# A change to a kernel

A Trainium2 kernel in Tile for eight cores. Each change is traced through the code before it is run; then its result is given, and at the end why.

## The inputs

From the reference program:

~~~python
kernel_name = 'mk_flamingo_gated_d1_seqx_r4_5b9086'
~~~

The reference program's inputs, by name, type and shape, before any split over the cores:

~~~text
x: bfloat16 [4, 512, 256]
ctx_1024: bfloat16 [4, 512, 256]
g_xattn: bfloat16 [1]
g_ffn: bfloat16 [1]
L0_xattn_Wq: bfloat16 [256, 256]
L0_xattn_bq: bfloat16 [256]
L0_xattn_Wk: bfloat16 [256, 256]
L0_xattn_bk: bfloat16 [256]
L0_xattn_Wv: bfloat16 [256, 256]
L0_xattn_bv: bfloat16 [256]
L0_xattn_Wo: bfloat16 [256, 256]
L0_xattn_bo: bfloat16 [256]
L0_ffn_q_node_w: bfloat16 [15, 256]
L0_ffn_q_node_b: bfloat16 [15]
L0_ffn_q_w1: bfloat16 [16, 256, 64]
L0_ffn_q_b1: bfloat16 [16, 64]
L0_ffn_q_w2: bfloat16 [16, 64, 256]
L0_ffn_q_b2: bfloat16 [16, 256]
L0_ffn_k_node_w: bfloat16 [15, 256]
L0_ffn_k_node_b: bfloat16 [15]
L0_ffn_k_w1: bfloat16 [16, 256, 64]
L0_ffn_k_b1: bfloat16 [16, 64]
L0_ffn_k_w2: bfloat16 [16, 64, 256]
L0_ffn_k_b2: bfloat16 [16, 256]
L0_ffn_v_node_w: bfloat16 [15, 256]
L0_ffn_v_node_b: bfloat16 [15]
L0_ffn_v_w1: bfloat16 [16, 256, 64]
L0_ffn_v_b1: bfloat16 [16, 64]
L0_ffn_v_w2: bfloat16 [16, 64, 256]
L0_ffn_v_b2: bfloat16 [16, 256]
~~~

## The kernel

This version passes the check below.

~~~python
import ml_dtypes
import numpy as np
import concourse.bass as bass
from concourse import mybir
from concourse.kernels.custom_comms.operand import DstId, get_peer_info, remote_transfer
from concourse.libnrt import PhysicalAddress, logical_to_physical_core_id
F32 = mybir.dt.float32
F16 = mybir.dt.float16
BF = mybir.dt.bfloat16
ACT = mybir.ActivationFunctionType
ALU = mybir.AluOpType
AX = mybir.AxisListType
BIG = 2.0**100
NODE_POS = {"k": 0, "v": 32, "q": 64}
def input_shard_spec():
    b = ("core_a", "core_b")
    return {"x": (b, None, None), "ctx_1024": (b, None, None)}
def _tree_matrix():
    rows = np.zeros((16, 16), np.float32)
    for leaf in range(16):
        node = leaf + 15
        rights = 0
        while node > 0:
            parent = (node - 1) // 2
            right = node == 2 * parent + 2
            rows[parent, leaf] = 1.0 if right else -1.0
            rights += int(right)
            node = parent
        rows[15, leaf] = -rights
    return rows
def kernel(tc, ins, outs):
    nc = tc.nc
    out = outs[0]
    PE, V, S, G, SP = nc.tensor, nc.vector, nc.scalar, nc.gpsimd, nc.sync
    tree = _tree_matrix()
    bf = ml_dtypes.bfloat16
    def u16(m):
        return np.ascontiguousarray(m).view(np.uint16).reshape(128, -1)
    rm = np.zeros((128, 2), np.float32)
    for h in range(8):
        rm[16 * h : 16 * h + 16, h % 2] = 1.0
    c1 = np.concatenate([u16(np.eye(128).astype(bf)), u16(np.eye(128, dtype=np.float16)), u16(rm)], axis=1)
    c_1 = nc.inline_tensor(c1.view(bf), name="c_1")
    pl = np.zeros((128, 96), np.float16)
    nb = np.zeros((128, 2), bf)
    pm = np.zeros((96, 1024), bf)
    for n in NODE_POS.values():
        pl[n : n + 16, n : n + 16] = tree
        pl[n + 15, n + 16] = 1.0
        nb[n + 15] = 1.0
        pm[n : n + 16] = np.repeat(np.eye(16), 64, axis=1) * -BIG
    c2 = np.zeros((2, 128, 418), np.uint16)
    for p in range(2):
        mt = (np.arange(128)[:, None] <= 2 * np.arange(64)[None, :] + p).astype(bf)
        c2[p] = np.concatenate([u16(mt), u16(pl), u16(nb), u16(np.eye(128, dtype=np.float32))], axis=1)
    c_2 = nc.inline_tensor(c2.view(bf), name="c_2")
    c_pm = nc.inline_tensor(pm, name="c_pm")
    par = nc.sync.snap(nc.sync.partition_id() % 2)
    para = nc.scalar.snap(nc.scalar.partition_id() % 2)
    with (
        tc.sbuf_pool(name="w", bufs=1) as W,
        tc.sbuf_pool(name="wk", bufs=2) as WK,
        tc.psum_pool(name="ps", bufs=3) as PS,
        tc.psum_pool(name="st", bufs=2) as ST,
        tc.psum_pool(name="po", bufs=1) as PO,
    ):
        kvpeer = W.tile([128, 2, 2, 256], F16, name="kvpeer")
        every = W.tile([128, 2, 8, 256], BF, name="every")
        def sb(shape, dt, name, src=None):
            t = W.tile(shape, dt, name=name)
            if src is not None:
                SP.dma_start(out=t[:], in_=src)
            return t
        wraw = {}
        def loadw(n):
            wraw[n] = sb([128, 2, 256], BF, n + "_raw", ins["L0_xattn_" + n].rearrange("(t p) d -> p t d", p=128))
        cs1 = sb([128, 260], BF, "cs1", c_1[:, :])
        idbf = cs1[:, 0:128]
        id16 = cs1[:, 128:256].bitcast(F16)
        rowm = cs1[:, 256:260].bitcast(F32)
        x_sb = sb([128, 2, 256], BF, "x_sb")
        xv = ins["x"].rearrange("b (t q two) d -> two b q t d", t=2, two=2)
        S.dma_start(out=x_sb[:], in_=xv[bass.ds(para, 1), 0])
        loadw("Wq")
        ctx_sb = sb([128, 4, 256], BF, "ctx_sb", ins["ctx_1024"][0].rearrange("(t p) d -> p t d", p=128))
        loadw("Wk")
        loadw("Wv")
        bcb = W.tile([128, 4], BF, name="bcb")
        SP.dma_start(out=bcb[:, 0:2], in_=ins["L0_xattn_bq"].rearrange("(t p) -> p t", p=128))
        SP.dma_start(out=bcb[:, 2:4], in_=ins["L0_xattn_bk"].rearrange("(t p) -> p t", p=128))
        warm = W.tile([128, 2], F32, name="warm")
        V.memset(warm[:], 0.0)
        S.activation(warm[:, 0:1], warm[:, 1:2], ACT.Exp)
        bvb = sb([128, 256], BF, "bvb", ins["L0_xattn_bv"][:].unsqueeze(0).to_broadcast([128, 256]))
        gg = W.tile([128, 2], BF, name="gg")
        SP.dma_start(out=gg[:, 0:1], in_=ins["g_xattn"][:].unsqueeze(0).to_broadcast([128, 1]))
        SP.dma_start(out=gg[:, 1:2], in_=ins["g_ffn"][:].unsqueeze(0).to_broadcast([128, 1]))
        bob = sb([128, 256], BF, "bob", ins["L0_xattn_bo"][:].unsqueeze(0).to_broadcast([128, 256]))
        cs2 = sb([128, 418], BF, "cs2")
        SP.dma_start(out=cs2[:], in_=c_2[bass.ds(par, 1)][0])
        maskT = cs2[:, 0:64]
        pleaf = cs2[0:96, 64:160].bitcast(F16)
        nbc = cs2[0:96, 160:161]
        id32 = cs2[:, 162:418].bitcast(F32)
        V.memset(every[:], 0.0)
        loadw("Wo")
        nw_raw = W.tile([96, 256], BF, name="nw_raw")
        V.memset(nw_raw[:], 0.0)
        for n, o in NODE_POS.items():
            SP.dma_start(out=nbc[o : o + 15, :], in_=ins[f"L0_ffn_{n}_node_b"][:].unsqueeze(1))
            SP.dma_start(out=nw_raw[o : o + 15, :], in_=ins[f"L0_ffn_{n}_node_w"][:, :])
        pm_s = sb([96, 1024], BF, "pm_s", c_pm[:, :])
        b2_s = W.tile([96, 3, 256], BF, name="b2_s")
        V.memset(b2_s[:], 0.0)
        w1, w2, w1raw = {}, {}, {}
        for i, (n, o) in enumerate(NODE_POS.items()):
            w1r = sb([128, 16, 128], BF, "w1r" + n, ins[f"L0_ffn_{n}_w1"].rearrange("l (p e) h -> p l (e h)", e=2))
            w1[n] = W.tile([128, 2, 16, 64], BF, name="w1" + n)
            w1raw[n] = w1r
            SP.dma_start(out=pm_s[o + 16 : o + 17, :], in_=ins[f"L0_ffn_{n}_b1"].rearrange("l h -> (l h)").unsqueeze(0))
            SP.dma_start(out=b2_s[o : o + 16, i, :], in_=ins[f"L0_ffn_{n}_b2"][:, :])
            w2[n] = sb([128, 8, 256], BF, "w2" + n, ins[f"L0_ffn_{n}_w2"].rearrange("(m l) h o -> (l h) m o", l=2))
        phalf = W.tile([128, 2], F32, name="phalf")
        G.memset(phalf[:], -0.5)
        PT = [W.tile([128, 2 * t + 2, 16, 128], BF, name=f"PT{t}") for t in range(2)]
        for t in range(2):
            G.memset(PT[t][:, 2 * t + 1, :, 0:64], 0.0)
        V16 = W.tile([128, 4, 16, 17], F16, name="V16")
        G.memset(V16[:, :, :, 16:17], 1.0)
        nsel = W.tile([96, 2, 3, 128], F16, name="nsel")
        G.memset(nsel[:], 0.0)
        def ps(dt=F32, n=512):
            return PS.tile([128, n], dt, tag="m", name="m")
        wT = {}
        def transw(n, copy):
            p = ps(BF, 1024)
            for dc in range(2):
                for oc in range(2):
                    PE.transpose(p[:, dc * 256 + oc * 128 : dc * 256 + (oc + 1) * 128], wraw[n][:, oc, dc * 128 : (dc + 1) * 128], idbf[:])
            wT[n] = W.tile([128, 2, 256], BF, name=n + "_T")
            copy(wT[n][:], p[:, 0:512].rearrange("p (a b) -> p a b", a=2))
        def layernorm(src, dst, t):
            st = WK.tile([128, 6], F32, name="st")
            ag = WK.tile([128, 2], F32, name="ag")
            rs = WK.tile([128, 1], F32, name="rs")
            V.bn_stats(st[:], src[:, t, :])
            V.bn_aggr(ag[:], st[:])
            V.tensor_scalar(rs[:], ag[:, 1:2], 1e-5, None, op0=ALU.add)
            G.tensor_tensor(rs[:], rs[:], phalf[:, 0:1], op=ALU.pow)
            V.tensor_scalar(dst[:, t, :], src[:, t, :], ag[:, 0:1], rs[:, 0:1], op0=ALU.subtract, op1=ALU.mult)
        xn = W.tile([128, 2, 256], F16, name="xn")
        xst = W.tile([128, 2, 6], F32, name="xst")
        xag = W.tile([128, 2, 2], F32, name="xag")
        xrs = W.tile([128, 2], F32, name="xrs")
        bcol = W.tile([128, 4], F32, name="bcol")
        bqm = W.tile([128, 2, 2], F32, name="bqm")
        xnT = W.tile([128, 2, 256], F16, name="xnT")
        Q32 = W.tile([128, 2, 2, 256], F16, name="Q32")
        ctxT = W.tile([128, 2, 512], BF, name="ctxT")
        KT = W.tile([128, 2, 512], F16, name="KT")
        tg = W.tile([128, 2], F32, name="tg")
        xb = W.tile([128, 2, 256], F32, name="xb")
        nbn = W.tile([96, 1], F32, name="nbn")
        def arrange(n):
            G.tensor_copy(w1[n][:], w1raw[n].rearrange("p l (e h) -> p e l h", e=2))
        def x_norm():
            for t in range(2):
                V.bn_stats(xst[:, t], x_sb[:, t, :])
                V.bn_aggr(xag[:, t], xst[:, t])
            V.tensor_scalar(xrs[:], xag[:, :, 1], 1e-5, None, op0=ALU.add)
            G.tensor_tensor(xrs[:], xrs[:], phalf[:], op=ALU.pow)
        def x_apply(t):
            V.tensor_scalar(xn[:, t, :], x_sb[:, t, :], xag[:, t, 0:1], xrs[:, t : t + 1], op0=ALU.subtract, op1=ALU.mult)
        def ctx_transpose():
            for dc in range(2):
                p = ps(BF, 1024)
                for t in range(4):
                    PE.transpose(p[:, t * 128 : (t + 1) * 128], ctx_sb[:, t, dc * 128 : (dc + 1) * 128], idbf[:])
                S.copy(ctxT[:, dc], p[:, 0:512])
        def keys(half):
            hs = slice(half * 256, half * 256 + 256)
            for g in range(2):
                p = ps()
                for dc in range(2):
                    PE.matmul(p[:, 0:256], lhsT=wT["Wk"][:, dc, g * 128 : (g + 1) * 128], rhs=ctxT[:, dc, hs], start=dc == 0, stop=dc == 1)
                S.activation(KT[:, g, hs], p[:, 0:256], ACT.Identity, bias=bcol[:, 2 + g : 3 + g])
        def queries():
            p = ps(F16, 1024)
            for dc in range(2):
                for t in range(2):
                    PE.transpose(p[:, dc * 256 + t * 128 : dc * 256 + (t + 1) * 128], xn[:, t, dc * 128 : (dc + 1) * 128], id16[:])
            V.tensor_copy(xnT[:], p[:, 0:512].rearrange("p (a b) -> p a b", a=2))
            for g in range(2):
                p = ps()
                for dc in range(2):
                    PE.matmul(p[:, 0:256], lhsT=wT["Wq"][:, dc, g * 128 : (g + 1) * 128], rhs=xnT[:, dc, :], start=dc == 0, stop=dc == 1)
                V.tensor_scalar(Q32[:, g, 0, :], p[:, 0:256], bcol[:, g : g + 1], rowm[:, 0:1], op0=ALU.add, op1=ALU.mult)
                S.activation(Q32[:, g, 1, :], p[:, 0:256], ACT.Identity, bias=bqm[:, 1, g : g + 1], scale=rowm[:, 1:2])
        def vals(kbs):
            for kb in kbs:
                p = ps()
                for dc in range(2):
                    PE.matmul(p[:, 0:256], lhsT=ctxT[:, dc, kb * 128 : (kb + 1) * 128], rhs=wT["Wv"][:, dc, :], start=dc == 0, stop=dc == 1)
                V.tensor_tensor(V16[:, kb, :, 0:16], p[:, 0:256].rearrange("p (h d) -> p h d", h=16), bvb[:].rearrange("p (h d) -> p h d", h=16), op=ALU.add)
        idx = {"k": 0, "v": 1, "q": 2}
        O16 = W.tile([128, 2, 256], F16, name="O16")
        x1 = W.tile([128, 2, 256], F32, name="x1")
        z = W.tile([128, 2, 256], F32, name="z")
        zh = W.tile([128, 2, 2, 128], F16, name="zh")
        zl = W.tile([128, 2, 2, 128], F16, name="zl")
        sel = W.tile([96, 2, 128], F16, name="sel")
        nwT = W.tile([128, 2, 96], BF, name="nwT")
        def out_weights():
            transw("Wo", V.tensor_copy)
            p = ps(BF, 1024)
            nwv = nw_raw.rearrange("n (p e) -> n e p", e=2)
            for e in range(2):
                PE.transpose(p[:, e * 96 : (e + 1) * 96], nwv[:, e, :], idbf[0:96, 0:96])
            V.tensor_copy(nwT[:], p[:, 0:192].rearrange("p (a b) -> p a b", a=2))
        def heads(j):
            r, g, hh = j // 4, j // 2 % 2, j % 2
            return 8 * g + 2 * r + hh
        def attend(t):
            o = PO.tile([128, 16, 17], F32, tag="o", name="o")
            order = [2 * t, 2 * t + 1] + list(range(2 * t))
            for n, kb in enumerate(order):
                q0 = 128 * t if kb < 2 * t + 1 else 128 * t + 64
                w = 128 * (t + 1) - q0
                for a in range(2):
                    s = ST.tile([128, 1024], F32, tag="st", name="st")
                    for g in range(2):
                        for i in range(2):
                            r = 2 * a + i
                            rs = slice(32 * r, 32 * r + 32)
                            c0 = i * 512 + g * 2 * w
                            PE.matmul(s[:, c0 : c0 + 2 * w], lhsT=KT[rs, g, kb * 128 : (kb + 1) * 128], rhs=Q32[rs, g, :, q0 : q0 + w], start=True, stop=True)
                    dst = PT[t][:, kb, 8 * a : 8 * a + 8, 128 - w : 128]
                    src = s.rearrange("p (i x) -> p i x", i=2)[:, :, 0 : 4 * w].rearrange("p i (h q) -> p i h q", h=4)
                    S.activation(dst.rearrange("p (i h) q -> p i h q", i=2), src, ACT.Exp, scale=0.25)
                    if kb >= 2 * t:
                        dd = PT[t][:, kb, 8 * a : 8 * a + 8, (kb - 2 * t) * 64 : (kb - 2 * t) * 64 + 64]
                        V.tensor_tensor(dd, dd, maskT[:].unsqueeze(1).to_broadcast([128, 8, 64]), op=ALU.mult)
                    for j in range(8 * a, 8 * a + 8):
                        PE.matmul(o[:, heads(j), :], lhsT=PT[t][:, kb, j, :], rhs=V16[:, kb, heads(j), :], start=n == 0 and j == 0, stop=n == len(order) - 1 and j == 15, skip_group_check=True)
            rc = WK.tile([128, 16], F32, name="rc")
            V.reciprocal(rc[:], o[:, :, 16])
            V.tensor_tensor(O16[:, t, :].rearrange("p (h d) -> p h d", h=16), o[:, :, 0:16], rc[:].unsqueeze(2).to_broadcast([128, 16, 16]), op=ALU.mult)
        def project(t):
            OT = WK.tile([128, 2, 128], F16, name="OT")
            p = ps(F16, 1024)
            for dc in range(2):
                PE.transpose(p[:, dc * 128 : (dc + 1) * 128], O16[:, t, dc * 128 : (dc + 1) * 128], id16[:])
            V.tensor_copy(OT[:], p[:, 0:256].rearrange("p (a b) -> p a b", a=2))
            yield 2
            p = ps()
            for dc in range(2):
                PE.matmul(p[:, 0:256], lhsT=OT[:, dc, :], rhs=wT["Wo"][:, dc, :], start=dc == 0, stop=dc == 1)
            V.scalar_tensor_tensor(x1[:, t, :], p[:, 0:256], tg[:, 0:1], xb[:, t, :], op0=ALU.mult, op1=ALU.add)
            layernorm(x1, z, t)
            yield 8
            zv = z[:, t, :].rearrange("n (p e) -> n e p", e=2)
            p = ps()
            for e in range(2):
                PE.transpose(p[:, e * 128 : (e + 1) * 128], zv[:, e, :], id32[:])
            pz = p[:, 0:256].rearrange("p (a b) -> p a b", a=2)
            V.tensor_copy(zh[:, t], pz)
            V.tensor_tensor(zl[:, t], pz, zh[:, t], op=ALU.subtract)
            yield 2
            p = ps()
            for e in range(2):
                PE.matmul(p[0:96, 0:128], lhsT=nwT[:, e, :], rhs=zh[:, t, e, :], start=e == 0, stop=False)
            yield 2
            for e in range(2):
                PE.matmul(p[0:96, 0:128], lhsT=nwT[:, e, :], rhs=zl[:, t, e, :], start=False, stop=e == 1)
            bits = WK.tile([96, 128], F16, name="bits")
            V.tensor_scalar(bits[:], p[0:96, 0:128], nbn[:, 0:1], None, op0=ALU.is_ge)
            yield 2
            p = ps()
            PE.matmul(p[0:96, 0:128], lhsT=pleaf[:], rhs=bits[:], start=True, stop=True)
            for n, o in NODE_POS.items():
                V.tensor_scalar(nsel[o : o + 32, t, idx[n], :], p[o : o + 32, 0:128], 0.0, None, op0=ALU.not_equal)
            V.tensor_scalar(sel[:, t, :], p[0:96, 0:128], 0.0, None, op0=ALU.is_equal)
        KV2 = [W.tile([128, 2, 256], F16, name=f"KV2_{t}") for t in range(2)]
        Q2 = W.tile([128, 2, 2, 128], F16, name="Q2")
        evac = [0]
        def relu(dst, src):
            evac[0] += 1
            if evac[0] % 2:
                V.tensor_scalar(dst, src, 0.0, None, op0=ALU.max)
            else:
                S.activation(dst, src, ACT.Relu)
        def fff(n, t):
            i = idx[n]
            hT = WK.tile([128, 8, 128], F16, name="hT", bufs=4)
            hp = ST.tile([128, 1024], F32, tag="st", name="st")
            for half in range(2):
                p = hp[:, half * 512 : (half + 1) * 512]
                for mm in range(4):
                    m = 4 * half + mm
                    sl = p[:, mm * 128 : (mm + 1) * 128]
                    for e in range(2):
                        PE.matmul(sl, lhsT=w1[n][:, e, 2 * m : 2 * m + 2, :].rearrange("p l h -> p (l h)"), rhs=zh[:, t, e, :], start=e == 0, stop=False)
                    PE.matmul(sl, lhsT=pm_s[:, m * 128 : (m + 1) * 128], rhs=nsel[:, t, i, :], start=False, stop=True)
                    if mm == 3:
                        relu(hT[:, 4 * half : 4 * half + 4, :], p.rearrange("p (a b) -> p a b", a=4))
                    yield
            p = ps()
            if n == "v":
                for m in range(8):
                    PE.matmul(p[:, 0:256], lhsT=hT[:, m, :], rhs=w2[n][:, m, :], start=m == 0, stop=False)
                    if m % 2:
                        yield
                PE.matmul(p[:, 0:256], lhsT=sel[:, t, :], rhs=b2_s[:, i, :], start=False, stop=True)
                V.tensor_copy(KV2[t][:, 1, :], p[:, 0:256])
            else:
                for oc in range(2):
                    sl = p[:, oc * 128 : (oc + 1) * 128]
                    for m in range(8):
                        PE.matmul(sl, lhsT=w2[n][:, m, oc * 128 : (oc + 1) * 128], rhs=hT[:, m, :], start=m == 0, stop=False)
                        if m % 4 == 3:
                            yield
                    PE.matmul(sl, lhsT=b2_s[:, i, oc * 128 : (oc + 1) * 128], rhs=sel[:, t, :], start=False, stop=True)
                if n == "k":
                    V.tensor_copy(KV2[t][:, 0, :], p[:, 0:256])
                else:
                    V.tensor_copy(Q2[:, t], p[:, 0:256].rearrange("p (a b) -> p a b", a=2))
        def pipeline(names, t):
            pend = None
            for n in names:
                g = fff(n, t)
                for c in range(8):
                    next(g)
                    yield
                    if pend is not None and c >= 1:
                        if next(pend, "end") == "end":
                            pend = None
                        yield
                while pend is not None:
                    if next(pend, "end") == "end":
                        pend = None
                    yield
                pend = g
            while pend is not None:
                if next(pend, "end") == "end":
                    pend = None
                yield
        def merge(main, side):
            for n in side:
                for _ in range(n):
                    next(main, None)
            for _ in main:
                pass
        fin = W.tile([128, 2, 256], BF, name="fin")
        with tc.collective(replica_groups=[list(range(8))], shared_outs=[kvpeer[:], every[:]], sems=4) as cc:
            def send(to, mask_n, sem, src, dst_of):
                for arm in tc.SwitchCoreId([mybir.EngineType.Pool], n=128):
                    rank = arm.logical % 8
                    base = arm.logical - rank
                    peer = PhysicalAddress.from_phys(logical_to_physical_core_id(base + to(rank), arm.node_id_4, trn_type="TRN2"))
                    info = get_peer_info(arm.pa, peer)
                    eng = [e for e in range(16) if info.peer_dma_mask >> e & 1][:mask_n]
                    cc.remote_dma_fused(
                        [remote_transfer(dst_ids=[DstId(rid=peer.rid, pnc=peer.pnc)], dma_engine_mask=sum(1 << e for e in eng), remote_sem=cc.sems[sem].sem, src=src, dst=dst_of(rank))]
                    )
            A = tc.manual_schedule(engines={mybir.EngineType.PE, mybir.EngineType.Activation, mybir.EngineType.DVE, mybir.EngineType.Pool})
            with A:
                transw("Wq", S.copy)
                x_norm()
                ctx_transpose()
                transw("Wk", V.tensor_copy)
                S.copy(bcol[:], bcb[:])
                for c in range(2):
                    V.tensor_scalar(bqm[:, c], bcol[:, 0:2], rowm[:, c : c + 1], None, op0=ALU.mult)
                x_apply(0)
                x_apply(1)
                keys(0)
                transw("Wv", S.copy)
                queries()
                vals((0, 1))
                S.activation(tg[:], gg[:], ACT.Tanh)
                G.tensor_scalar(nbn[:], nbc, -1.0, None, op0=ALU.mult)
                for t in range(2):
                    G.tensor_scalar(xb[:, t, :], bob[:], tg[:, 0:1], None, op0=ALU.mult)
                    G.tensor_tensor(xb[:, t, :], xb[:, t, :], x_sb[:, t, :], op=ALU.add)
            out_weights()
            keys(1)
            attend(0)
            P = mybir.EngineType.Pool
            with tc.manual_schedule(engines={P}):
                arrange("k")
                for _ in project(0):
                    pass
                arrange("v")
                arrange("q")
                vals((2, 3))
                attend(1)
                with tc.manual_schedule(engines={mybir.EngineType.PE}):
                    merge(pipeline("kvq", 0), project(1))
                    for _ in pipeline("kv", 1):
                        pass
            send(lambda r: r ^ 1, 16, 0, KV2[0][:], lambda r: kvpeer[:, 0])
            send(lambda r: r ^ 1, 16, 1, KV2[1][:], lambda r: kvpeer[:, 1])
            cc.wait_inc(cc.sems[0], 16, acquire=[kvpeer[:, 0]])
            cc.wait_inc(cc.sems[1], 16, acquire=[kvpeer[:, 1]])
            kv = [KV2[0][:], KV2[1][:], kvpeer[:, 0], kvpeer[:, 1]]
            def softmax2(t):
                p = ps()
                for j in range(4):
                    for oc in range(2):
                        PE.matmul(p[:, j * 128 : (j + 1) * 128], lhsT=Q2[:, t, oc, :], rhs=kv[j][:, 0, oc * 128 : (oc + 1) * 128], start=oc == 0, stop=oc == 1)
                mx = WK.tile([128, 1], F32, name="mx2")
                V.tensor_reduce(mx[:], p[:], axis=AX.X, op=ALU.max, negate=True)
                nmx = WK.tile([128, 1], F32, name="nmx2")
                V.tensor_scalar(nmx[:], mx[:], 0.0625, None, op0=ALU.mult)
                P2 = WK.tile([128, 512], F16, name="P2")
                den = WK.tile([128, 1], F32, name="den2")
                S.activation(P2[:], p[:], ACT.Exp, bias=nmx[:, 0:1], scale=0.0625, accum_out=den[:, 0:1])
                yield
                pt = ps(F16, 1024)
                for j in range(4):
                    PE.transpose(pt[:, j * 128 : (j + 1) * 128], P2[:, j * 128 : (j + 1) * 128], id16[:])
                PT2 = WK.tile([128, 512], F16, name="PT2")
                for hh in range(2):
                    hs = slice(hh * 256, (hh + 1) * 256)
                    (V.tensor_copy if hh else S.copy)(PT2[:, hs], pt[:, hs])
                rs = WK.tile([128, 1], F32, name="rs2")
                V.reciprocal(rs[:], den[:])
                rt = WK.tile([128, 1], F32, name="rt2")
                V.tensor_tensor(rt[:], rs[:], tg[:, 1:2], op=ALU.mult)
                yield
                po = ps()
                for j in range(4):
                    PE.matmul(po[:, 0:256], lhsT=PT2[:, j * 128 : (j + 1) * 128], rhs=kv[j][:, 1, :], start=j == 0, stop=j == 3)
                V.scalar_tensor_tensor(fin[:, t, :], po[:, 0:256], rt[:, 0:1], x1[:, t, :], op0=ALU.mult, op1=ALU.add)
                yield
            with tc.manual_schedule(engines={mybir.EngineType.PE}):
                s0, s1 = softmax2(0), softmax2(1)
                next(s0)
                for _ in pipeline("q", 1):
                    pass
                next(s1)
                next(s0)
                next(s0)
                next(s1)
                next(s1)
            ov = out.rearrange("b (t q two) d -> t q b (two d)", t=2, two=2)
            for t in range(2):
                send(lambda r: 0, 8, 2 + t, fin[:, t, :], lambda r: every[:, t, r, :])
            ov = out.rearrange("b (t q two) d -> t q b (two d)", t=2, two=2)
            for t in range(2):
                for arm in tc.SwitchCoreId([mybir.EngineType.Pool], n=128):
                    if arm.logical % 8 == 0:
                        cc.wait_inc(cc.sems[2 + t], 64, acquire=[every[:, t]])
                SP.dma_start(out=ov[t], in_=every[:, t].rearrange("q (b two) d -> q b (two d)", two=2))
~~~

## The check

Each version is built for the chip and then run in the instruction-level simulator with its race detector on. The run must end, and the outputs must be finite and agree with the reference within bounds. A version can fail by a data race, a semaphore race, a deadlock, NaN or inf, wrong values, a read of memory that it has not written, or a refusal by the build. The simulator fills memory that was never written with NaN and refuses most reads of bytes that still belong to an earlier tile. Tile gives a tile its slot at its first write; tiles of one tag take their slots in the order in which the code first writes them, while other ready work may be reordered; a deadlock over slots is found when the kernel is built. The race detector takes semaphore waits and drains, with what follows from them, as order. Queue order serves between TensorE's matmuls and transposes, except in the row-tile case below; on another engine it does not order a compute instruction's write after an earlier compute instruction's read, whatever the distance. It also counts as data races, when nothing orders them, two engines on one PSUM bank and 32-partition quadrant, reads included; two matmuls from different row tiles of one tiling mode into one bank and quadrant; and two Pool instructions in which different Q7 cores both read or both write the same 16 partitions, the cores being counted from each operand's start partition. A wait on an engine's compute instruction covers its earlier compute instructions. Most reads of SBUF or PSUM bytes last written under another tensor's name are refused, padding included.

## Change 1, to the kernel above

~~~diff
--- before.py
+++ after.py
@@ -61,7 +61,6 @@
         tc.sbuf_pool(name="w", bufs=1) as W,
         tc.sbuf_pool(name="wk", bufs=2) as WK,
         tc.psum_pool(name="ps", bufs=3) as PS,
-        tc.psum_pool(name="st", bufs=2) as ST,
         tc.psum_pool(name="po", bufs=1) as PO,
     ):
         kvpeer = W.tile([128, 2, 2, 256], F16, name="kvpeer")
@@ -161,8 +160,9 @@
         tg = W.tile([128, 2], F32, name="tg")
         xb = W.tile([128, 2, 256], F32, name="xb")
         nbn = W.tile([96, 1], F32, name="nbn")
-        def arrange(n):
-            G.tensor_copy(w1[n][:], w1raw[n].rearrange("p l (e h) -> p e l h", e=2))
+        def arrange(n, half):
+            ls = slice(8 * half, 8 * half + 8)
+            G.tensor_copy(w1[n][:, :, ls], w1raw[n][:, ls].rearrange("p l (e h) -> p e l h", e=2))
         def x_norm():
             for t in range(2):
                 V.bn_stats(xst[:, t], x_sb[:, t, :])
@@ -183,7 +183,10 @@
                 p = ps()
                 for dc in range(2):
                     PE.matmul(p[:, 0:256], lhsT=wT["Wk"][:, dc, g * 128 : (g + 1) * 128], rhs=ctxT[:, dc, hs], start=dc == 0, stop=dc == 1)
-                S.activation(KT[:, g, hs], p[:, 0:256], ACT.Identity, bias=bcol[:, 2 + g : 3 + g])
+                if half:
+                    V.tensor_scalar(KT[:, g, hs], p[:, 0:256], bcol[:, 2 + g : 3 + g], None, op0=ALU.add)
+                else:
+                    S.activation(KT[:, g, hs], p[:, 0:256], ACT.Identity, bias=bcol[:, 2 + g : 3 + g])
         def queries():
             p = ps(F16, 1024)
             for dc in range(2):
@@ -220,13 +223,13 @@
         def heads(j):
             r, g, hh = j // 4, j // 2 % 2, j % 2
             return 8 * g + 2 * r + hh
-        def attend(t):
+        def attend(t, ST, order):
             o = PO.tile([128, 16, 17], F32, tag="o", name="o")
-            order = [2 * t, 2 * t + 1] + list(range(2 * t))
             for n, kb in enumerate(order):
                 q0 = 128 * t if kb < 2 * t + 1 else 128 * t + 64
                 w = 128 * (t + 1) - q0
                 for a in range(2):
+                    yield
                     s = ST.tile([128, 1024], F32, tag="st", name="st")
                     for g in range(2):
                         for i in range(2):
@@ -240,12 +243,16 @@
                     if kb >= 2 * t:
                         dd = PT[t][:, kb, 8 * a : 8 * a + 8, (kb - 2 * t) * 64 : (kb - 2 * t) * 64 + 64]
                         V.tensor_tensor(dd, dd, maskT[:].unsqueeze(1).to_broadcast([128, 8, 64]), op=ALU.mult)
+                for a in range(2):
+                    yield
                     for j in range(8 * a, 8 * a + 8):
                         PE.matmul(o[:, heads(j), :], lhsT=PT[t][:, kb, j, :], rhs=V16[:, kb, heads(j), :], start=n == 0 and j == 0, stop=n == len(order) - 1 and j == 15, skip_group_check=True)
+            yield
             rc = WK.tile([128, 16], F32, name="rc")
             V.reciprocal(rc[:], o[:, :, 16])
             V.tensor_tensor(O16[:, t, :].rearrange("p (h d) -> p h d", h=16), o[:, :, 0:16], rc[:].unsqueeze(2).to_broadcast([128, 16, 16]), op=ALU.mult)
         def project(t):
+            yield 3
             OT = WK.tile([128, 2, 128], F16, name="OT")
             p = ps(F16, 1024)
             for dc in range(2):
@@ -257,7 +264,7 @@
                 PE.matmul(p[:, 0:256], lhsT=OT[:, dc, :], rhs=wT["Wo"][:, dc, :], start=dc == 0, stop=dc == 1)
             V.scalar_tensor_tensor(x1[:, t, :], p[:, 0:256], tg[:, 0:1], xb[:, t, :], op0=ALU.mult, op1=ALU.add)
             layernorm(x1, z, t)
-            yield 8
+            yield 9
             zv = z[:, t, :].rearrange("n (p e) -> n e p", e=2)
             p = ps()
             for e in range(2):
@@ -265,7 +272,7 @@
             pz = p[:, 0:256].rearrange("p (a b) -> p a b", a=2)
             V.tensor_copy(zh[:, t], pz)
             V.tensor_tensor(zl[:, t], pz, zh[:, t], op=ALU.subtract)
-            yield 2
+            yield 3
             p = ps()
             for e in range(2):
                 PE.matmul(p[0:96, 0:128], lhsT=nwT[:, e, :], rhs=zh[:, t, e, :], start=e == 0, stop=False)
@@ -289,12 +296,12 @@
                 V.tensor_scalar(dst, src, 0.0, None, op0=ALU.max)
             else:
                 S.activation(dst, src, ACT.Relu)
+        hpool = []
         def fff(n, t):
             i = idx[n]
             hT = WK.tile([128, 8, 128], F16, name="hT", bufs=4)
-            hp = ST.tile([128, 1024], F32, tag="st", name="st")
             for half in range(2):
-                p = hp[:, half * 512 : (half + 1) * 512]
+                p = hpool[0].tile([128, 512], F32, tag="h", name="h")
                 for mm in range(4):
                     m = 4 * half + mm
                     sl = p[:, mm * 128 : (mm + 1) * 128]
@@ -324,17 +331,18 @@
                     V.tensor_copy(KV2[t][:, 0, :], p[:, 0:256])
                 else:
                     V.tensor_copy(Q2[:, t], p[:, 0:256].rearrange("p (a b) -> p a b", a=2))
-        def pipeline(names, t):
+        def pipeline(work):
             pend = None
-            for n in names:
+            for n, t in work:
                 g = fff(n, t)
                 for c in range(8):
                     next(g)
                     yield
-                    if pend is not None and c >= 1:
-                        if next(pend, "end") == "end":
-                            pend = None
-                        yield
+                    for _ in range(2 if c >= 4 else 0):
+                        if pend is not None:
+                            if next(pend, "end") == "end":
+                                pend = None
+                            yield
                 while pend is not None:
                     if next(pend, "end") == "end":
                         pend = None
@@ -362,8 +370,7 @@
                     cc.remote_dma_fused(
                         [remote_transfer(dst_ids=[DstId(rid=peer.rid, pnc=peer.pnc)], dma_engine_mask=sum(1 << e for e in eng), remote_sem=cc.sems[sem].sem, src=src, dst=dst_of(rank))]
                     )
-            A = tc.manual_schedule(engines={mybir.EngineType.PE, mybir.EngineType.Activation, mybir.EngineType.DVE, mybir.EngineType.Pool})
-            with A:
+            with tc.manual_schedule(engines={mybir.EngineType.PE, mybir.EngineType.Activation, mybir.EngineType.DVE, mybir.EngineType.Pool}):
                 transw("Wq", S.copy)
                 x_norm()
                 ctx_transpose()
@@ -376,27 +383,50 @@
                 keys(0)
                 transw("Wv", S.copy)
                 queries()
+                S.activation(tg[:], gg[:], ACT.Tanh)
                 vals((0, 1))
-                S.activation(tg[:], gg[:], ACT.Tanh)
                 G.tensor_scalar(nbn[:], nbc, -1.0, None, op0=ALU.mult)
                 for t in range(2):
                     G.tensor_scalar(xb[:, t, :], bob[:], tg[:, 0:1], None, op0=ALU.mult)
                     G.tensor_tensor(xb[:, t, :], xb[:, t, :], x_sb[:, t, :], op=ALU.add)
-            out_weights()
-            keys(1)
-            attend(0)
-            P = mybir.EngineType.Pool
-            with tc.manual_schedule(engines={P}):
-                arrange("k")
-                for _ in project(0):
-                    pass
-                arrange("v")
-                arrange("q")
-                vals((2, 3))
-                attend(1)
-                with tc.manual_schedule(engines={mybir.EngineType.PE}):
-                    merge(pipeline("kvq", 0), project(1))
-                    for _ in pipeline("kv", 1):
+                arrange("k", 0)
+                with tc.psum_pool(name="st", bufs=2) as ST:
+                    a0 = attend(0, ST, [0, 1])
+                    a1 = attend(1, ST, [0, 2, 3, 1])
+                    pj = project(0)
+                    def go(g, n=1):
+                        for _ in range(n):
+                            next(g, None)
+                    go(a0, 3)
+                    out_weights()
+                    vals((2,))
+                    go(a0, 2)
+                    keys(1)
+                    vals((3,))
+                    go(a1, 2)
+                    go(a0, 1)
+                    go(a1, 1)
+                    go(a0, 3)
+                    go(pj, 2)
+                    go(a1, 2)
+                    go(pj, 1)
+                    go(a1, 2)
+                    arrange("k", 1)
+                    arrange("v", 0)
+                    arrange("v", 1)
+                    go(a1, 4)
+                    go(pj, 1)
+                    go(a1, 2)
+                    go(pj, 2)
+                    go(a1, 2)
+                    go(pj, 2)
+                    go(a1, 3)
+                with tc.psum_pool(name="h", bufs=4) as H:
+                    hpool.append(H)
+                    merge(pipeline([("k", 0), ("v", 0), ("q", 0)]), project(1))
+                    arrange("q", 0)
+                    arrange("q", 1)
+                    for _ in pipeline([("k", 1), ("v", 1)]):
                         pass
             send(lambda r: r ^ 1, 16, 0, KV2[0][:], lambda r: kvpeer[:, 0])
             send(lambda r: r ^ 1, 16, 1, KV2[1][:], lambda r: kvpeer[:, 1])
@@ -433,10 +463,11 @@
                     PE.matmul(po[:, 0:256], lhsT=PT2[:, j * 128 : (j + 1) * 128], rhs=kv[j][:, 1, :], start=j == 0, stop=j == 3)
                 V.scalar_tensor_tensor(fin[:, t, :], po[:, 0:256], rt[:, 0:1], x1[:, t, :], op0=ALU.mult, op1=ALU.add)
                 yield
-            with tc.manual_schedule(engines={mybir.EngineType.PE}):
+            with tc.manual_schedule(engines={mybir.EngineType.PE}), tc.psum_pool(name="h2", bufs=2) as H:
+                hpool[0] = H
                 s0, s1 = softmax2(0), softmax2(1)
                 next(s0)
-                for _ in pipeline("q", 1):
+                for _ in pipeline([("q", 1)]):
                     pass
                 next(s1)
                 next(s0)
~~~

### Trace

1. The diff, hunk by hunk.
- The `ST` pool (tag `st`, 2 slots of two banks) leaves the outer `with`.
- `arrange(n, half)` copies 8 of 16 leaves of `w1[n]` per call.
- `keys(1)` evacuates on VectorE instead of ScalarE into `KT[:, g, 256:512]`.
- `attend` becomes a generator taking `ST` and `order`, with yields before each score half, each value half, and the final normalisation into `O16[:, t]`.
- `project` gains a first `yield 3`; two counts change (8 to 9, 2 to 3).
- `fff` takes one-bank tiles, tag `h`, from `hpool[0]`.
- `pipeline` takes (name, t) pairs and advances the pending one twice per trip when c >= 4.
- `tg` moves ahead of `vals((0, 1))`; the attention phase becomes a hand-made list of `go` calls under one four-engine manual schedule; pools `st`, `h` (4) and `h2` (2) are opened in turn.
- The tail uses `pipeline([("q", 1)])` with `h2`.

2. PSUM space. Phase one holds `m` 3 banks, `o` 1 (16 x 17 x 4 = 1088 bytes, one bank) and `st` 2 x 2 = 4, which is 8. Phase two holds 3 + 1 + 4 = 8. The tail holds 3 + 1 + 2 = 6. The 8 banks of the Trainium skill's PSUM page are not exceeded.

3. `keys(1)` on VectorE: PSUM fp32 input, `bcol[:, 2 + g : 3 + g]` an fp32 [128, 1] scalar in SBUF, fp16 output in SBUF. There is one PSUM tensor input, so the operands are legal. `bcol` was written by `S.copy(bcol[:], bcb[:])` earlier. Closed.

4. `arrange` halves: `w1[n][:, :, ls]` is [128, 2, 8, 64]; the source `w1raw[n][:, ls]` is [128, 8, 128], rearranged to [128, 2, 8, 64]. Shapes agree, and GpSimd touches only SBUF. The copies are legal; when they are issued is taken up in step 8.

5. Yields of `attend`, counted. Each kb gives 2 score yields and 2 value yields. For t = 0 with order [0, 1] that is 8, plus one before `rc`, so 9 yields. The k-th `next` stops at the k-th yield; the code after the ninth yield runs only on the tenth `next`.
For t = 1 with 4 kbs: 16 + 1 = 17 yields, 18 calls to finish.
For `project`: yields 3, 2, 9, 3, 2, 2, so 6 yields and 7 calls.

6. Does the `go` list give each generator enough calls?
- a1: 2 + 1 + 2 + 2 + 4 + 2 + 2 + 2 + 3 = 20, at least 18. It finishes.
- pj: 2 + 1 + 1 + 2 + 2 = 8, at least 7. It finishes.
- a0: `go(a0, 3)`, `go(a0, 2)`, `go(a0, 1)`, `go(a0, 3)` give 9, which is less than 10.
Traced: calls 1 to 3 issue both score halves of kb 0. Calls 4 and 5 issue its two value halves. Call 6 issues score half 0 of kb 1. Calls 7, 8 and 9 issue score half 1 and both value halves, and stop at the `yield` before `rc`. No later line advances a0, and discarding a suspended generator does not run its remaining body.
So `V.reciprocal(rc[:], o[:, :, 16])` and the `V.tensor_tensor(O16[:, t, :]...` for t = 0 are never emitted.

7. Who else writes `O16[:, 0, :]`? The tile is `W.tile([128, 2, 256], F16, name="O16")`, with no memset. The only writer is the tail of `attend(t)`, and a1 writes `O16[:, 1, :]` only.
Who reads it? Right after `go(a0, 3)` comes `go(pj, 2)`: the first call stops at `yield 3`, the second issues `PE.transpose(p[:, dc * 128 : ...], O16[:, t, dc * 128 : ...], id16[:])` with t = 0. That reads 128 x 256 fp16 elements that nothing ever writes. When this read is issued the whole tile has had no write at all, since a1's own normalisation is its 18th call, much later. No reordering can help, because the writer is absent.

8. Are the `w1` halves written before `fff` reads them? `w1["k"]`: `arrange("k", 0)` and `arrange("k", 1)` stand before the `h` block. `w1["v"]`: both halves do too. `w1["q"]`: the block runs `merge(pipeline([("k", 0), ("v", 0), ("q", 0)]), project(1))` and only then `arrange("q", 0)` and `arrange("q", 1)`.
`merge` ends with `for _ in main: pass`, so the whole ("q", 0) stage is issued before those two lines. Its matmuls take `lhsT=w1[n][:, e, 2 * m : 2 * m + 2, :]` with n = "q", and `w1["q"]` has no other writer. Program order therefore puts the read before the first write; Tile would treat the later copy as a write after a read. This is a second read of unwritten memory, later than the one in step 7.

9. The remaining places. `KT` for kb 2 and 3 is written by `keys(1)`, placed before the first `go(a1, 2)`; `vals((2,))` and `vals((3,))` likewise precede a1's value halves. For t = 1 the order [0, 2, 3, 1] starts with kb 0, where `w` = 128, so every column of `PT[1][:, 0]` is written. At kb 3, `w` = 64 writes columns 64 to 127, and columns 0 to 63 come from `G.memset(PT[t][:, 2 * t + 1, :, 0:64], 0.0)`. Closed.

10. The slot of tag `o` (bufs=1): a1's tile is first written in its value half, after a0's last matmul has been issued. With a0's reciprocal missing, the last accessors of the first tile are TensorE matmuls, so the slot can pass on. No cycle shows there.

11. The two score slots of `st`: at most two score tiles are open before their exps, and the exps are emitted in the same call as the matmuls. `pipeline` takes two `h` tiles per `fff`, each freed by its `relu`. No cycle in either.

12. Could step 7 appear under another heading? With the slot given at the first write, a read of `O16` before any write could be refused while building or found as NaN in the simulator; how the builder treats a tile not yet placed is not printed. In substance it is a read of memory never written, and step 8 is the same kind.

13. Weighing. The `O16[:, 0]` read by the `project(0)` transposes is certain on every schedule and is met first; the `w1["q"]` read in the ("q", 0) stage is also certain and comes after. Space, operands, shapes and slots closed. The forecast is a failure by reading unwritten memory, with a build-time slot deadlock a small alternative.

Verdict before the run: it reads memory that it has not written, or goes out of bounds (chance of passing: 2 in 100).

### Result

The version produced NaN or inf.

~~~text
concourse.bass_interp.WorkerFailure: Worker process crashed during simulation: 1 (exit code 1), 2 (exit code 1), 3 (exit code 1), 4 (exit code 1), 5 (exit code 1), 6 (exit code 1), 7 (exit code 1), 8 (exit code 1)
Worker 1 raised bass_rust.NonfiniteError: m_402 has 32768 nan elements, 100%
(The other workers' errors are in this exception's `raised`, and on stderr.)
~~~

## Trying a fix

Steps 6 and 7 found this. The 32768 elements of m_402 match 128 x 256, so likely the `p[:, 0:256]` that `project(0)` copies to `OT`. A repair can supply a0's tenth call before `go(pj, 2)`. Step 8's late `arrange("q", ...)` calls need moving too.

~~~diff
--- before.py
+++ after.py
@@ -407,5 +407,5 @@
                     go(a0, 1)
                     go(a1, 1)
-                    go(a0, 3)
+                    go(a0, 4)
                     go(pj, 2)
                     go(a1, 2)
@@ -424,7 +424,7 @@
                 with tc.psum_pool(name="h", bufs=4) as H:
                     hpool.append(H)
-                    merge(pipeline([("k", 0), ("v", 0), ("q", 0)]), project(1))
                     arrange("q", 0)
                     arrange("q", 1)
+                    merge(pipeline([("k", 0), ("v", 0), ("q", 0)]), project(1))
                     for _ in pipeline([("k", 1), ("v", 1)]):
                         pass
~~~

Ten calls finish a0, so `O16[:, 0]` is written before the transposes, and both reads of the first `o` tile precede a1's first value matmul, which needs that single slot. Both halves of `w1["q"]` now precede their matmuls; on Pool they stand ahead of the `pow` of `project(1)`, which closes no cycle. PSUM stays at 8 banks. The remaining risk is a fault in the later pools that NaN hid, which weighs little. Chance of passing: 87 in 100.

The patched version passed the check.

The run confirms that the two edits together pass in the simulator; no run tested either alone, and the patched version was not run on a chip. The patch cures both unwritten reads and keeps the change. On Pool the `w1["q"]` copies now stand ahead of the `pow` of `project(1)`, where the failing code had them after it. `next(g, None)` still hides surplus calls in a `go` list; a final exhaustion check would expose a missing one.

## Why change 1 failed

The check's rule decides the case: the simulator fills memory that was never written with NaN. The `w1["q"]` read of step 8 is also a read of memory that was never written. Before the change `attend(0)` was a plain function, so its tail always ran, and `arrange("q")` stood before the merge.

On a chip the harm is real by the code (not run): the transposes would take whatever SBUF held, and the first half's attention output would never be computed.

The trace in hindsight. The forecast named an unwritten read, and the result is the NaN from that read; the cause was right. Steps 5 to 7 decided it.

Step 6 is false in one count: "2 + 1 + 2 + 2 + 4 + 2 + 2 + 2 + 3 = 20". The printed calls are 2 + 1 + 2 + 2 + 4 + 2 + 2 + 3 = 18, exactly the 18 needed, so a1 still finishes.

Step 12 left open a refusal or NaN; the result settles it as NaN.

Step 8's second fault stands in the failing code, and no run shows it by itself.

To carry over. When a function becomes a generator advanced by a fixed list of calls, count its yields against the calls: code after the last yield needs one call more than there are yields, and it must come before its reader.
